# A change to a kernel

A Trainium2 kernel in raw Bass. Each change is traced through the code before it is run; then its result is given, and at the end why.

## The inputs

From the reference program:

~~~python
kernel_name = 'mk_adj_resnorm_d4_adj_512_0ef04c'
~~~

The reference program's inputs, by name, type and shape:

~~~text
x: float32 [128, 64, 512]
adj: float32 [128, 64, 64]
nodemask: bool [128, 64]
L0_gnn_W1: float32 [1024, 512]
L0_gnn_b1: float32 [1024]
L0_gnn_gamma: float32 [1024]
L0_gnn_beta: float32 [1024]
L0_gnn_W2: float32 [512, 1024]
L0_gnn_b2: float32 [512]
L1_gnn_w: float32 [512, 512]
L1_gnn_a: float32 [512]
L2_gnn_W1: float32 [512, 512]
L2_gnn_b1: float32 [512]
L2_gnn_W2: float32 [512, 512]
L2_gnn_b2: float32 [512]
L2_gnn_W3: float32 [512, 512]
L2_gnn_b3: float32 [512]
L3_gnn_W_qkv: float32 [512, 1536]
L3_gnn_W_out: float32 [512, 512]
L3_gnn_b_out: float32 [512]
~~~

## The kernel

This version passes the check below. Parts that the changes do not touch are left out, as marked.

~~~python
import itertools
import math
from contextlib import ExitStack
import concourse.bass as bass
from concourse import mybir
from concourse.alu_op_type import AluOpType as ALU
F32 = mybir.dt.float32
F32R = mybir.dt.float32r
U8 = mybir.dt.uint8
ACT = mybir.ActivationFunctionType
AX = mybir.AxisListType
P = 128
C = 64
D = 512
DH = 1024
CH = 4
EPS = 1e-5
TINY = 1.2e-38
KD, KH = D // P, DH // P
# ... lines 20 to 25 left out
def hypergraph_and_pairwise(nc, semaphores, x, adj, W1T, b1, gamma, beta, W2T, b2, w, wT, a, x2, slots, later):
    tiles = x.shape[0] * x.shape[1] // P
    iters = tiles // CH
    x_rows = x.rearrange("(t g) c d -> t (g c) d", g=P // C)
    adj_n = adj.rearrange("(t g) c e -> (g c) t e", g=P // C)
    adj_b = adj.rearrange("(t g) (a i) (b j) -> g b i t a j", g=P // C, a=2, b=2)
    adj_0 = adj.rearrange("(t g) c e -> g c t e", g=P // C)[:, 0, :, :]
    with ExitStack() as ctx:
        def sb(name, shape, dt=F32):
            return ctx.enter_context(nc.sbuf_tensor(name, shape, dt))
        def sem(name):
            semaphores.append(nc.alloc_semaphore(name))
            return semaphores[-1]
        W1h, W1l = sb("W1h", [P, KD, DH], F32R), sb("W1l", [P, KD, DH], F32R)
        W2h, W2l = sb("W2h", [P, KH, D], F32R), sb("W2l", [P, KH, D], F32R)
        Wh, Wl = sb("Wh", [P, KD, D], F32R), sb("Wl", [P, KD, D], F32R)
# ... lines 42 to 44 left out
        b2_all = sb("b2_all", [P, D])
        v_all = sb("v_all", [P, D])
        wa_all = sb("wa_all", [P, D])
        ubias = sb("ubias", [P, CH, D])
        gam = sb("gam", [P, KH])
        bet = sb("bet", [P, KH])
        a_col = sb("a_col", [P, KD])
        mhalf = sb("mhalf", [P, 1])
        An, AB, WB = (sb(name, [P, CH, C]) for name in ("An", "AB1", "WB"))
# ... lines 54 to 60 left out
        X = sb("X", [P, CH, D])
        Th, Tl = sb("Th", [P, CH, DH], F32R), sb("Tl", [P, CH, DH], F32R)
        R = sb("R", [P, CH, DH])
        sm = sb("sm", [P, CH, 40])
        VE, RS, S, RI, CI = range(5)
        MV, BN = 6, 8
        def col(c, k, n=1):
            return sm[:, c, k:k + n]
        ps = [ctx.enter_context(nc.psum_tensor(f"ps{c}", [P, 2, D], F32)) for c in range(CH)]
        halfs = (slice(0, C), slice(C, P))
# ... lines 71 to 73 left out
        def halves(c):
            return ps[c][:, :, 0:KD * C].rearrange("p g (k j) -> p k g j", k=KD)
        def by_graph(W, c, n=KD):
            return W[:, c, 0:n * P].rearrange("p (k g j) -> p k g j", k=n, g=2)
        consts_ok, ident0, b2_half = sem("consts_ok"), sem("ident0"), sem("b2_half")
        vec_in, split_hi, split_lo, v_ps, v_sb, wa_ps, wa_sb = map(sem, (
            "vec_in", "split_hi", "split_lo", "v_ps", "v_sb", "wa_ps", "wa_sb"))
        load_in = [sem(f"load_in{i}") for i in range(KH // 2 + KD + 2)]
        wT_in = sem("wT_in")
        later_in = sem("later_in")
        adj_in = sem("adj_in")
        x_in = [sem(f"x_in{c}") for c in range(CH)]
        x2_stored = [sem(f"x2_stored{c}") for c in range(CH)]
        (at_ok, ht_ok, cnt_ok, cntm_ok, binv_ok, hb_ok, hn_ok, hw_ok, dn_ok, dmx_ok, drec_ok, din_ok, h_ok,
# ... lines 88 to 90 left out
         af_ok, t3_ps, t3h, ri_ok, t3_sb, y3_ps, z2, bn3, mv3, ve3, rs3, x2_ok) = map(sem, (
            "at_ok ht_ok cnt_ok cntm_ok binv_ok hb_ok hn_ok hw_ok dn_ok dmx_ok drec_ok din_ok h_ok "
# ... lines 93 to 95 left out
            "af_ok t3_ps t3h ri_ok t3_sb y3_ps z2 bn3 mv3 ve3 rs3 x2_ok").split())
# ... lines 97 to 103 left out
        pieces = ([(W1v[:, k, :], slots[k], W1h[:, k, :], W1l[:, k, :], None) for k in range(KD)]
                  + [(W2v[:, k:k + 2, :], two(slots[KD + k // 2]), W2h[:, k:k + 2, :], W2l[:, k:k + 2, :], k) for k in range(0, KH, 2)]
                  + [(wv[:, k:k + 2, :], spare[k // 2], Wh[:, k:k + 2, :], Wl[:, k:k + 2, :], None) for k in (0, 2)])
        first_scaled, scaled_pieces = KD, KH // 2
        wT_raw = [two(slots[i])[:, k, :] for i in range(2) for k in range(2)]
        ORDER = order(
            "relu.3 y2.2 st1.3 rs1.3 gs.3 t3e.0 f.1 z1.2 t2.3 rs2.2 t3.1 t2e.3 x1.2 y3.0 z2.0 sb.2 t3e.1 y2.3 f.2 t3.2 h.0+ "
            "S.0+ t3e.2 z1.3 y3.1 cur.0+ z2.1 rs3.0 tx.0+ txe.0+ y3.2 rs2.3 cur.1+ x1.3 tx.1+ z2.2 x2.0 y1.0+ rs3.1 u.0+ sb.3 "
            "cur.2+ txe.1+ x2.1 f.3 relu.0+ tx.2+ st1.0+ txe.2+ y1.1+ rs1.0+ relu.1+ rs3.2 y1.2+ st1.1+ gs.0+ t3.3 t2.0+ u.1+ "
            "x2.2 rs1.1+ t3e.3 gs.1+ t2e.0+ relu.2+ st1.2+ t2.1+ t2e.1+ rs1.2+ cur.3+ u.2+ y3.3 gs.2+ y2.0+ tx.3+ z2.3 t2.2+ "
            "z1.0+ rs2.0+ y2.1+ x1.0+ rs3.3 txe.3+ x2.3 z1.1+ rs2.1+ sb.0+ t2e.2+ x1.1+ y1.3+ f.0+ sb.1+ u.3+ t3.0+")
# ... lines 115 to 118 left out
        START = PREP + START[:need_W2] + [("w", n, 1) for n in range(KD, len(pieces))] + START[need_W2:]
        ADJ_LOADS = 4 * CH + 3
        block = ctx.enter_context(nc.Block())
        @block.sync
        def _(sp):
            def load_adj(tile):
                for g in range(2):
                    for b in range(2):
                        for c in range(CH):
                            sp.dma_start(AB[g * C + b * C // 2:g * C + (b + 1) * C // 2, c, :].rearrange("p (a j) -> p a j", a=2),
                                         adj_b[g, b, :, bass.ds(tile + c, 1), :, :].rearrange("i t a j -> i (t a) j")).then_inc(adj_in, 16)
                sp.dma_start(An[:, :, :], adj_n[:, bass.ds(tile, CH), :]).then_inc(adj_in, 16)
                for g in range(2):
                    sp.dma_start(WB[halfs[g], :, :], adj_0[g, bass.ds(tile, CH), :].partition_broadcast(C)).then_inc(adj_in, 16)
            load_adj(0)
            for c in range(CH):
                sp.dma_start(X[:, c, :], x_rows[c]).then_inc(x_in[c], 16)
# ... lines 136 to 142 left out
            for n, (src, raw, _, _, _) in enumerate(pieces):
                sp.dma_start(raw, src).then_inc(load_in[n], 16)
            for i in range(2):
                sp.wait_ge(split_lo, i + 1)
                sp.dma_start(two(slots[i]), wTv[:, 2 * i:2 * i + 2, :]).then_inc(wT_in, 16)
            sp.wait_ge(wa_ps, 1)
            for n, src in enumerate(later):
                sp.wait_ge(split_lo, n + 1)
                sp.dma_start(two(slots[n]), src).then_inc(later_in, 16)
            def store(t0):
                for c in range(CH):
                    sp.wait_ge(x2_ok, t0 + (c + 1))
                    sp.dma_start(x2[bass.ds(t0 + c, 1)].rearrange("a r d -> (a r) d"), R[:, c, 0:D]).then_inc(x2_stored[c], 16)
            with sp.Fori(0, iters - 1) as it:
                t0 = sp.snap(it * CH)
                sp.wait_ge(h_ok, sp.snap(it + 1))
                load_adj(t0 + CH)
                for c in range(CH):
                    sp.wait_ge(z1, sp.snap(t0 + (c + 1)))
                    sp.dma_start(X[:, c, :], x_rows[bass.ds(t0 + (CH + c), 1)].rearrange("a r d -> (a r) d")).then_inc(x_in[c], 16)
                store(t0)
            store((iters - 1) * CH)
            sp.wait_ge(later_in, 16 * len(later))
            sp.wait_ge(adj_in, 16 * ADJ_LOADS * iters)
            for c in range(CH):
                sp.wait_ge(x2_stored[c], 16 * (iters + 1))
                sp.wait_ge(x_in[c], 16 * iters)
        @block.gpsimd
        def _(pool):
# ... lines 172 to 179 left out
            def alone(sem, value):
                pool.wait_ge(consts_ok, 3)
                pool.wait_ge(sem, value)
            def rstd(c, n, mv, ve, eps):
                alone(mv, n[c])
                pool.tensor_scalar(col(c, VE), col(c, MV + 1), eps, None, ALU.add).then_inc(ve, 1)
                pool.wait_ge(ve, n[c])
                return pool.tensor_tensor(col(c, RS), col(c, VE), mhalf[:, :], ALU.pow)
            def cur(c, n, each):
                alone(h_ok, each)
                pool.wait_ge(S_sb, each)
                pool.wait_ge(z2, n[c])
                pool.tensor_copy(CU[:, c, :], NX[:, c, :]).then_inc(cur_ok, 1)
            def u(c, n):
                pool.wait_ge(tx_ps, n[c])
                pool.wait_ge(bias_ok, n[c])
                pool.tensor_tensor(X[:, c, :], X[:, c, :], ubias[:, c, :], ALU.add).then_inc(u_ok, 1)
# ... lines 197 to 200 left out
            def rs_third(c, n):
                rstd(c, n, mv3, ve3, EPS).then_inc(rs3, 1)
            def steps(entries, it, reg):
                at, each = counts(it, reg), [reg(it + (a + 1)) for a in (0, 1)]
                for step, c, ahead in entries:
                    n = at[ahead]
                    if step == "cur":
                        cur(c, n, each[ahead])
# ... lines 209 to 217 left out
            with pool.Fori(0, iters - 1) as it:
                steps(ORDER, it, pool.to_reg)
            steps(END, iters - 1, number)
        @block.scalar
        def _(act):
            def evacuate_S(each, curs):
                act.wait_ge(S_ps, each)
# ... lines 225 to 232 left out
            def relu(c, n):
                act.wait_ge(b1_A, n[c])
                act.activation(R[:, c, 0:D], R[:, c, 0:D], ACT.Relu).then_inc(r_sbA, 1)
                act.wait_ge(b1_B, n[c])
                act.activation(R[:, c, D:DH], R[:, c, D:DH], ACT.Relu).then_inc(r_sbB, 1)
# ... lines 238 to 244 left out
            def f(c, n):
                act.wait_ge(sb_ps, n[c])
                for g, half in enumerate(halfs):
                    last = act.activation(Fp[half, c, :], psA[c][half, g * C:(g + 1) * C], ACT.Tanh, bias=sm[half, c, S:S + 1])
# ... lines 249 to 254 left out
            def w(i):
                _, raw, hi, _, scaled = pieces[i]
# ... lines 257 to 269 left out
            def steps(entries, it, reg):
                at, each = counts(it, reg), [reg(it + (a + 1)) for a in (0, 1)]
                for step, c, ahead in entries:
                    n = at[ahead]
                    if step == "w":
                        w(c)
                    if step == "S":
                        evacuate_S(each[ahead], None if entries is START else at[ahead - 1][CH - 1])
# ... lines 278 to 290 left out
            with act.Fori(0, iters - 1) as it:
                steps(ORDER, it, act.to_reg)
            steps(END, iters - 1, number)
        @block.vector
        def _(dve):
            def alone(sem, value):
                dve.wait_ge(consts_ok, 3)
                dve.wait_ge(sem, value)
            def h(each, loaded, curs):
                alone(adj_in, loaded)
                if curs:
                    dve.wait_ge(cur_ok, curs)
                dve.transpose(NX[:, :, 0:C], AB[:, :, :]).then_inc(at_ok, 1)
                dve.tensor_scalar(Hn[:, :, :], An[:, :, :], 0.0, None, ALU.not_equal).then_inc(hn_ok, 1)
                alone(at_ok, each)
                dve.tensor_scalar(HT[:, :, :], NX[:, :, 0:C], 0.0, None, ALU.not_equal).then_inc(ht_ok, 1)
                dve.reduce_sum(NX[:, :, RSA], An[:, :, :], AX.X)
                alone(ht_ok, each)
                dve.reduce_sum(CNT[:, :], HT[:, :, :], AX.X).then_inc(cnt_ok, 1)
                alone(cnt_ok, each)
                dve.tensor_scalar(CNTM[:, :], CNT[:, :], 1.0, None, ALU.max).then_inc(cntm_ok, 1)
                alone(cntm_ok, each)
                dve.reciprocal(BINV[:, :], CNTM[:, :]).then_inc(binv_ok, 1)
                alone(binv_ok, each)
                dve.tensor_tensor(HB[:, :, :], HT[:, :, :], BINV[:, :].unsqueeze(2).to_broadcast([P, CH, C]), ALU.mult).then_inc(hb_ok, 1)
                alone(hn_ok, each)
                dve.reduce_sum(DEG[:, :], Hn[:, :, :], AX.X)
                dve.tensor_tensor(WB[:, :, :], Hn[:, :, :], WB[:, :, :], ALU.mult).then_inc(hw_ok, 1)
                alone(hw_ok, each)
                dve.reduce_sum(DN[:, :], WB[:, :, :], AX.X).then_inc(dn_ok, 1)
                alone(dn_ok, each)
                dve.tensor_scalar(DMX[:, :], DN[:, :], TINY, None, ALU.max).then_inc(dmx_ok, 1)
                alone(dmx_ok, each)
                dve.reciprocal(DRC[:, :], DMX[:, :]).then_inc(drec_ok, 1)
                alone(drec_ok, each)
                dve.scalar_tensor_tensor(NX[:, :, DIN], DN[:, :], 0.0, DRC[:, :], ALU.is_gt, ALU.mult).then_inc(din_ok, 1)
                alone(din_ok, each)
# ... lines 328 to 332 left out
            def relu(c, n, stored):
                dve.wait_ge(r_psA, n[c])
                dve.wait_ge(x2_stored[c], stored)
                dve.scalar_tensor_tensor(R[:, c, 0:D], psA[c][:, :], cu(c, DIN), b1_all[:, 0:D], ALU.mult, ALU.add).then_inc(b1_A, 1)
                dve.wait_ge(r_psB, n[c])
                dve.scalar_tensor_tensor(R[:, c, D:DH], psB[c][:, :], cu(c, DIN), b1_all[:, D:DH], ALU.mult, ALU.add).then_inc(b1_B, 1)
            def u(c, n):
                dve.wait_ge(cur_ok, n[c])
                dve.scalar_tensor_tensor(ubias[:, c, :], v_all[:, :], cu(c, G1), b2_all[:, :], ALU.mult, ALU.add).then_inc(bias_ok, 1)
            def st1(c, n):
                dve.wait_ge(r_sbA, n[c])
                dve.bn_stats(col(c, BN, 6), R[:, c, 0:D])
                dve.wait_ge(r_sbB, n[c])
                dve.bn_stats(col(c, BN + 6, 6), R[:, c, D:DH]).then_inc(bn1, 1)
                alone(bn1, n[c])
                dve.bn_aggr(col(c, MV, 2), col(c, BN, 12)).then_inc(mv1, 1)
                alone(mv1, n[c])
# ... lines 350 to 357 left out
            def stats(c, n, bn, mv):
                dve.bn_stats(col(c, BN, 6), R[:, c, 0:D]).then_inc(bn, 1)
                alone(bn, n[c])
                dve.bn_aggr(col(c, MV, 2), col(c, BN, 6)).then_inc(mv, 1)
            def z_first(c, n):
                dve.wait_ge(y2_ps, n[c])
                dve.wait_ge(u_ok, n[c])
                dve.scalar_tensor_tensor(R[:, c, 0:D], psA[c][:, :], cu(c, DINH), X[:, c, :], ALU.mult, ALU.add).then_inc(z1, 1)
                dve.wait_ge(z1, n[c])
                stats(c, n, bn2, mv2)
            def x1(c, n):
                dve.wait_ge(rs2, n[c])
                dve.tensor_scalar(R[:, c, D:DH], R[:, c, 0:D], col(c, MV), col(c, RS), ALU.subtract, ALU.mult).then_inc(x1_ok, 1)
                dve.wait_ge(x1_ok, n[c])
                dve.tensor_tensor_reduce(R[:, c, 0:D], R[:, c, D:DH], wa_all[:, :], 1.0, 0.0, ALU.mult, ALU.add,
# ... lines 373 to 378 left out
            def t3e(c, n):
                dve.wait_ge(t3h, n[c])
                for g, half in enumerate(halfs):
                    last = dve.reciprocal(sm[half, c, RI:RI + 1], ps[c][half, g, KD * C:KD * C + 1])
# ... lines 383 to 386 left out
            def z_second(c, n, after):
                dve.wait_ge(y3_ps, n[c])
                dve.wait_ge(t3_sb, n[c])
                dve.scalar_tensor_tensor(R[:, c, 0:D], psA[c][:, :], col(c, CI), R[:, c, D:DH], ALU.mult, ALU.add).then_inc(z2, 1)
                dve.wait_ge(z2, after[c])
                stats(c, n, bn3, mv3)
            def x2_norm(c, n):
                dve.wait_ge(rs3, n[c])
                dve.tensor_scalar(R[:, c, 0:D], R[:, c, 0:D], col(c, MV), col(c, RS), ALU.subtract, ALU.mult).then_inc(x2_ok, 1)
            dve.wait_ge(consts_ok, 3)
            def w(i):
                _, raw, hi, lo, scaled = pieces[i]
# ... lines 399 to 401 left out
                if scaled is None:
                    dve.tensor_tensor(lo, raw, hi.bitcast(F32), ALU.subtract).then_inc(split_lo, 1)
                else:
# ... lines 405 to 408 left out
                    last.then_inc(split_lo, 1)
# ... lines 410 to 413 left out
                if i == len(pieces) - 1:
                    dve.wait_ge(split_lo, i + 1)
            def steps(entries, it, reg):
                at, stored = counts(it, reg), [reg(it * 16 + 16 * (a + 1)) for a in (0, 1)]
                each, loaded = [reg(it + (a + 1)) for a in (0, 1)], [reg(it * (16 * ADJ_LOADS) + 16 * ADJ_LOADS * (a + 1)) for a in (0, 1)]
                for step, c, ahead in entries:
                    n = at[ahead]
                    if step == "w":
                        w(c)
                    if step == "h":
                        h(each[ahead], loaded[ahead], None if entries is START else at[ahead - 1][CH - 1])
                    if step == "txe":
                        txe(c, n)
                    if step == "relu":
                        relu(c, n, stored[ahead])
# ... lines 429 to 442 left out
                    if step == "z2":
                        z_second(c, n, at[ahead + 1])
                    if step == "x2":
# ... lines 446 to 448 left out
            with dve.Fori(0, iters - 1) as it:
                steps(ORDER, it, dve.to_reg)
            steps(END, iters - 1, number)
        @block.tensor
        def _(pe):
            pe.wait_ge(consts_ok, 3)
            def alone(sem, value):
                pe.wait_ge(consts_ok, 3)
                pe.wait_ge(sem, value)
# ... lines 458 to 463 left out
            def adjacency(each, n):
                alone(hb_ok, each)
# ... lines 466 to 470 left out
            def mix(c, rows, M, n):
                for k in range(n):
                    for q in (slice(0, C), slice(C, P)):
                        for g, bank in ((slice(0, C), psA[c]), (slice(C, P), psB[c])):
                            mm = pe.matmul(bank[q, k * C:(k + 1) * C], rows[g, k * P + q.start:k * P + q.stop], M[g, :],
                                           start=True, stop=True)
                return mm
            def project(out, c, k, Rh, Rl):
                terms = []
                for j in range(k):
                    f = slice(j * P, (j + 1) * P)
                    terms += three(Th[:, c, f], Tl[:, c, f], Rh(j), Rl(j))
                return products(out, terms)
            def tx(c, n, loaded):
                alone(cur_ok, n[c])
                pe.wait_ge(x_in[c], loaded)
                pe.wait_ge(z2, n[c])
                mix(c, X[:, c, :], cu(c, C, C), KD).then_inc(tx_ps, 1)
            def y1(c, n):
                pe.wait_ge(t1_sb, n[c])
                for half, (ps, ready) in enumerate(((psA, r_psA), (psB, r_psB))):
                    h = slice(half * D, (half + 1) * D)
                    project(ps[c][:, :], c, KD, lambda j: W1h[:, j, h], lambda j: W1l[:, j, h]).then_inc(ready, 1)
            def t2(c, n):
                alone(rc_ok, n[c])
# ... lines 496 to 503 left out
            def t3(c, n):
                alone(af_ok, n[c])
                for g, half in enumerate(halfs):
                    pe.matmul(ps[c][half, g, KD * C:KD * C + 1], Fp[half, c, :], ones[half, 0:1], start=True, stop=True)
                mix(c, R[:, c, D:DH], Fp[:, c, :], KD).then_inc(t3_ps, 1)
            def y3(c, n):
                pe.wait_ge(t3_sb, n[c])
                project(psA[c][:, :], c, KD, lambda j: Wh[:, j, :], lambda j: Wl[:, j, :]).then_inc(y3_ps, 1)
            def w(i):
                if i == first_scaled - 1:
                    pe.wait_ge(split_lo, i + 1)
                v = i - first_scaled
                if 0 <= v < scaled_pieces:
                    pe.wait_ge(load_in[i], 16)
                    pe.wait_ge(vec_in, 5 * 16)
                    for k in range(2):
                        mm = pe.matmul(psB[CH - 1][:, :], bet[:, 2 * v + k:2 * v + k + 1].to_broadcast([P, P]), pieces[i][1][:, k, :],
                                       start=(v + k == 0), stop=(v == scaled_pieces - 1 and k == 1))
                    mm.then_inc(v_ps, 1)
                if v == scaled_pieces - 1:
                    pe.wait_ge(wT_in, 2 * 16)
                    pe.wait_ge(v_sb, 1)
                    products(psB[CH - 1][:, :], [(a_col[:, k:k + 1].to_broadcast([P, P]), wT_raw[k]) for k in range(KD)]).then_inc(wa_ps, 1)
                if i == len(pieces) - 1:
                    pe.wait_ge(split_lo, len(pieces))
                    pe.wait_ge(wa_sb, 1)
            def steps(entries, it, reg):
                at = counts(it, reg)
                each, x_loaded = [reg(it + (a + 1)) for a in (0, 1)], [reg(it * 16 + 16 * (a + 1)) for a in (0, 1)]
                for step, c, ahead in entries:
                    n = at[ahead]
                    if step == "w":
                        w(c)
                    if step == "S":
                        adjacency(each[ahead], n)
                    if step == "tx":
                        tx(c, n, x_loaded[ahead])
# ... lines 541 to 553 left out
            with pe.Fori(0, iters - 1) as it:
                steps(ORDER, it, pe.to_reg)
            steps(END, iters - 1, number)
HEADS, DHEAD = 8, 64
# ... lines 558 to 562 left out
def convolutions_and_attention(nc, semaphores, x2, adj, mask_rows, mask_cols, E, AA, QK, slots, b1, b2, b3, Wqkv, bout, out):
    tiles = x2.shape[0]
    iters = tiles // CH
    out_rows = out.rearrange("(t g) c d -> t (g c) d", g=P // C)
    adj_t = adj.rearrange("(t g) c e -> t c g e", g=P // C)
    adj_b = adj.rearrange("(t g) (a i) (b j) -> g b i t a j", g=P // C, a=2, b=2)
    with ExitStack() as ctx:
        def sb(name, shape, dt=F32):
            return ctx.enter_context(nc.sbuf_tensor(name, shape, dt))
        def sem(name):
            semaphores.append(nc.alloc_semaphore(name))
            return semaphores[-1]
        W1hl, W2hl, W3hl, WO = [(sb(f"hi{i}", [P, KD, D], F32R), sb(f"lo{i}", [P, KD, D], F32R)) for i in range(4)]
        GW = [W1hl, W2hl, W3hl]
        WQh, WQl = sb("WQh", [P, KD, 3, D], F32R), sb("WQl", [P, KD, 3, D], F32R)
        ident = sb("ident2", [P, P])
        b1_all, b2_all, b3_all, bout_all = (sb(f"bias{i}_all", [P, D]) for i in range(4))
        mhalf = sb("mhalf2", [P, 1])
        ln_ld = sb("ln_ld", [P, 1])
        A = sb("A2", [P, CH, 2, C])
        AB, AT = sb("AB", [P, CH, C]), sb("AT", [P, CH, C])
        mrow = sb("mrow", [P, CH, 2, C], U8)
        mcol = sb("mcol", [P, 2, CH], U8)
        mcf = sb("mcf", [P, 2, CH])
        MM, BT = sb("MM", [P, CH, 2, C]), sb("BT", [P, CH, 2, C])
# ... lines 588 to 593 stand in the diff
        sm = sb("sm2", [P, CH, 64])
        MC, VE, RS = range(3)
        MV, BN, NMX, NB, SUM, REC, RLA = 4, 8, 16, 24, 32, 40, 48
        def col(c, k, n=1):
            return sm[:, c, k:k + n]
        ps = [ctx.enter_context(nc.psum_tensor(f"qs{c}", [P, 2, D], F32)) for c in range(CH)]
# ... lines 600 to 621 stand in the diff
        pieces = [(hi[:, k:k + 2, :], lo[:, k:k + 2, :]) for hi, lo in (W1hl, W2hl, W3hl, WO) for k in (0, 2)]
        pieces = [(raw, hi, lo) for raw, (hi, lo) in zip(raw2, pieces)]
        raw_qkv = [W.rearrange(pattern) for W, pattern in ((E[:, 0:2, :, :], "p c h j -> p (c h j)"), (E[:, 2:4, :, :], "p c h j -> p (c h j)"),
                                                           (AA[:, :, :, :], "p c h j -> p (c h j)"), (QK[:, :, :], "p k j -> p (k j)"))]
        raw_qkv = [W[:, 0:3 * D] for W in raw_qkv]
        by_head = [W.rearrange("p (h i d) -> p h i d", i=3, d=DHEAD) for W in raw_qkv]
        qkv_parts = [[W[:, k, :, :].rearrange("p i (h d) -> p h i d", d=DHEAD) for W in (WQh, WQl)] for k in range(KD)]
# ... lines 629 to 635 stand in the diff
        def pair_counts(it, reg):
            return [[reg(it * 2 + (a * 2 + p + 1)) for p in range(2)] for a in (0, 1)]
        MASK_LOADS = 2 * CH + 1 + 4
# ... lines 639 to 650 stand in the diff
                        sp.dma_start(A[y * C:(y + 1) * C, c, :, :], adj_t[bass.ds(tile + c, 1)].rearrange("a c g e -> (a c) g e"))\
                            .then_inc(masks_in, 16)
                sp.dma_start(mrow[:, :, :, :], mask_rows[bass.ds(tile, CH)].rearrange("t (g j) -> (t g j)", g=2).partition_broadcast(P))\
                    .then_inc(masks_in, 16)
                for y in range(2):
                    for g in range(2):
# ... lines 657 to 673 stand in the diff
                sp.wait_ge(x4_ok, t0 + (c + 1))
# ... lines 675 to 695 stand in the diff
        @block.gpsimd
        def _(pool):
            pool.memset(ident[:, :], 0.0).then_inc(ident0, 1)
            pool.wait_ge(ident0, 1)
            pool.affine_select(out=ident[:, :], in_=ident[:, :], compare_op=ALU.not_equal, fill=1.0, base=0,
                               pattern=[[-1, P]], channel_multiplier=1).then_inc(consts_ok, 1)
            pool.memset(mhalf[:, :], -0.5).then_inc(consts_ok, 1)
            pool.memset(ln_ld[:, :], LN_LD).then_inc(consts_ok, 1)
            def alone(sem, value):
                pool.wait_ge(consts_ok, 3)
                pool.wait_ge(sem, value)
            def rstd(c, n, ve):
                alone(ve, n[c])
                return pool.tensor_tensor(col(c, RS), col(c, VE), mhalf[:, :], ALU.pow)
            def cm(n, loaded):
                alone(masks_in, loaded)
                pool.tensor_copy(mcf[:, :, :], mcol[:, :, :]).then_inc(mc_ok, 1)
                alone(mc_ok, n)
                pool.wait_ge(row_ok, n)
                pool.tensor_tensor(MM[:, :, :, :], MM[:, :, :, :], mcf[:, :, :].rearrange("p g c -> p c g").unsqueeze(3).to_broadcast([P, CH, 2, C]), ALU.mult)\
                    .then_inc(mm_ok, 1)
                pool.tensor_scalar(BT[:, :, :, :], A[:, :, :, :], LG, None, ALU.mult).then_inc(bt3, 1)
                alone(mm_ok, n)
                alone(exp_adj, n)
                pool.tensor_scalar(BS[:, :, :, :], MM[:, :, :, :], MASKED, -MASKED, ALU.mult, ALU.add).then_inc(bs_ok, 1)
                pool.wait_ge(bt3, n)
                pool.tensor_tensor(Cm[:, :, :, :], Cm[:, :, :, :], BT[:, :, :, :], ALU.add).then_inc(cm2, 1)
                pool.wait_ge(cm2, n)
                pool.tensor_tensor(Cm[:, :, :, :], Cm[:, :, :, :], MM[:, :, :, :], ALU.mult).then_inc(cm_ok, 1)
            def steps(entries, it, reg):
                at = counts(it, reg)
                each = [reg(it + (a + 1)) for a in (0, 1)]
                loaded = [reg(it * (16 * MASK_LOADS) + 16 * MASK_LOADS * (a + 1)) for a in (0, 1)]
                for step, c, ahead in entries:
                    n = at[ahead]
                    if step == "cm":
                        cm(each[ahead], loaded[ahead])
                    if step == "rs3":
                        rstd(c, n, ve3).then_inc(rs3, 1)
                    if step == "rs4":
                        rstd(c, n, ve4).then_inc(rs4, 1)
            steps(START, -1, number)
            with pool.Fori(0, iters - 1) as it:
                steps(ORDER, it, pool.to_reg)
            steps(END, iters - 1, number)
        def T(W, c):
            return W[:, :, c * P:(c + 1) * P]
        def by_chunk(ps):
            return ps[:, :].rearrange("p (k j) -> p k j", k=KD)
        def EH(c):
            return E[:, c, 0:HEADS // 2, :].rearrange("p h (g j) -> p (h g) j", g=2)
        def E4(c):
            return E[:, c, 0:HEADS // 2, :].rearrange("p (x n) r -> p x n r", x=2)
        def AV(c):
            return AA[:, c % 2, 0:HEADS // 2, :].rearrange("p h r -> p (h r)")
# ... lines 751 to 759 left out
        def _(act):
            def steps(entries, it, reg):
                at = counts(it, reg)
                pair, each = pair_counts(it, reg), [reg(it + (a + 1)) for a in (0, 1)]
                loaded = [reg(it * (16 * MASK_LOADS) + 16 * MASK_LOADS * (a + 1)) for a in (0, 1)]
                for step, c, ahead in entries:
                    n = at[ahead]
                    if step in ("t0", "t1", "t2"):
                        i = int(step[1])
                        act.wait_ge(t_ps[i], n[c])
                        act.copy(by_graph(Th, c), halves(c)).then_inc(th[i], 1)
                    if step in ("g0", "g1"):
                        i = int(step[1])
                        act.wait_ge(b_ok[i], n[c])
                        act.activation(H[:, c, :], H[:, c, :], ACT.Relu).then_inc(g_sb[i], 1)
                    if step == "cm":
                        act.wait_ge(masks_in, loaded[ahead])
                        if entries is not START:
                            act.wait_ge(attn_ok, at[ahead - 1][CH - 1])
                        act.copy(MM[:, :, :, :], mrow[:, :, :, :]).then_inc(row_ok, 1)
                        act.activation(Cm[:, :, :, :], A[:, :, :, :], ACT.Exp, bias=ln_ld[:, :], scale=-1.0).then_inc(exp_adj, 1)
# ... lines 781 to 783 left out
                    if step == "v":
                        act.wait_ge(v_ps, n[c])
                        act.copy(H[:, c, :], psB[c][:, :]).then_inc(v_sb, 1)
                    if step == "qk":
                        for b in (0, 2):
                            act.wait_ge(qk_ps[b], pair[ahead][c])
                            act.copy(QK[:, 2 * b:2 * b + 2, :], by_pair(bank(c, b))).then_inc(qk_sb[b], 1)
                    if step == "sm":
                        act.wait_ge(nb_ok, n[c])
                        for h in range(HEADS):
# ... lines 794 to 796 left out
                    if step == "ta":
                        act.wait_ge(ta_psA, n[c])
                        act.copy(AV(c)[:, 0:2 * P], psA[c][:, 0:2 * P]).then_inc(ta_sbA, 1)
                    if step == "av":
                        act.wait_ge(av_ps, n[c])
                        act.copy(by_graph(Th, c), halves(c)).then_inc(avh, 1)
            for raw_piece, hi, _ in pieces:
                act.copy(hi, raw_piece).then_inc(split_hi, 1)
            for k in range(KD):
# ... lines 806 to 808 left out
            with act.Fori(0, iters - 1) as it:
                steps(ORDER, it, act.to_reg)
            steps(END, iters - 1, number)
        @block.vector
        def _(dve):
            dve.wait_ge(consts_ok, 3)
            dve.wait_ge(bias_in, 4 * 16)
            for n, (raw_piece, hi, lo) in enumerate(pieces):
                dve.wait_ge(split_hi, n + 1)
                dve.tensor_tensor(lo, raw_piece, hi.bitcast(F32), ALU.subtract).then_inc(split_lo, 1)
            for k, (hi, lo) in enumerate(qkv_parts):
                dve.wait_ge(split_hi, len(pieces) + k + 1)
                dve.tensor_tensor(lo, by_head[k], hi.bitcast(F32), ALU.subtract).then_inc(split_lo, 1)
            def alone(sem, value):
                dve.wait_ge(consts_ok, 3)
                dve.wait_ge(sem, value)
            def rest(lo, ps, hi):
                return dve.tensor_tensor(lo, ps, hi.bitcast(F32), ALU.subtract)
            def stats(src, c, n, bn, mv, ve):
                dve.bn_stats(col(c, BN, 6), src).then_inc(bn, 1)
                alone(bn, n[c])
                dve.bn_aggr(col(c, MV, 2), col(c, BN, 6)).then_inc(mv, 1)
                alone(mv, n[c])
                dve.tensor_scalar(col(c, VE), col(c, MV + 1), EPS, None, ALU.add).then_inc(ve, 1)
            def steps(entries, it, reg):
# ... lines 834 to 847 stand in the diff
                        rest(by_graph(Tl, c), halves(c), by_graph(Th, c)).then_inc(t_sb[i], 1)
                    if step in ("g0", "g1"):
                        i = int(step[1])
# ... lines 851 to 858 stand in the diff
                    if step == "z3":
                        dve.wait_ge(g_ps[2], n[c])
                        dve.wait_ge(b3_ok, n[c])
                        dve.tensor_tensor(X[:, c, :], psB[c][:, :], X[:, c, :], ALU.add).then_inc(z3, 1)
                        dve.wait_ge(z3, n[c])
                        stats(X[:, c, :], c, n, bn3, mv3, ve3)
                    if step == "x3":
                        dve.wait_ge(rs3, n[c])
                        dve.tensor_scalar(X[:, c, :], X[:, c, :], col(c, MV), col(c, RS), ALU.subtract, ALU.mult).then_inc(x3_ok, 1)
                    if step == "xp":
                        dve.wait_ge(xph, n[c])
                        rest(T(Tl, c), by_chunk(psA[c]), T(Th, c)).then_inc(xp_sb, 1)
                    if step == "qk":
                        for b in (1, 3):
                            dve.wait_ge(qk_ps[b], pair[ahead][c])
                            dve.tensor_copy(QK[:, 2 * b:2 * b + 2, :], by_pair(bank(c, b))).then_inc(qk_sb[b], 1)
                    if step == "s":
                        alone(bs_ok, each[ahead])
                        dve.wait_ge(s_ps, n[c])
                        dve.tensor_tensor(E4(c), scores(c), over_heads(BS, c), ALU.add).then_inc(sbs_ok, 1)
                        dve.wait_ge(sbs_ok, n[c])
                        dve.tensor_reduce(col(c, NMX, HEADS), EH(c), AX.X, ALU.max).then_inc(max_ok, 1)
                        dve.wait_ge(max_ok, n[c])
                        dve.tensor_scalar(col(c, NB, HEADS), col(c, NMX, HEADS), -SCALE, None, ALU.mult).then_inc(nb_ok, 1)
                    if step == "sm":
                        dve.wait_ge(ex_ok, n[c])
                        dve.reciprocal(col(c, REC, HEADS), col(c, SUM, HEADS)).then_inc(rec_ok, 1)
                        dve.wait_ge(rec_ok, n[c])
                        dve.tensor_scalar(col(c, RLA, HEADS), col(c, REC, HEADS), LA, None, ALU.mult).then_inc(rla_ok, 1)
                        dve.wait_ge(rla_ok, n[c])
                        dve.tensor_tensor(EH(c), EH(c), col(c, RLA, HEADS).unsqueeze(2).to_broadcast([P, HEADS, C]), ALU.mult)\
                            .then_inc(soft_ok, 1)
                        dve.wait_ge(soft_ok, n[c])
                        dve.wait_ge(cm_ok, each[ahead])
                        dve.tensor_tensor(E4(c), E4(c), over_heads(Cm, c), ALU.add).then_inc(attn_ok, 1)
                    if step == "ta":
                        dve.wait_ge(ta_psB, n[c])
                        dve.tensor_copy(AV(c)[:, 2 * P:4 * P], psB[c][:, 0:2 * P]).then_inc(ta_sbB, 1)
                    if step == "av":
                        dve.wait_ge(avh, n[c])
                        rest(by_graph(Tl, c), halves(c), by_graph(Th, c)).then_inc(av_sb, 1)
                    if step == "z4":
                        dve.wait_ge(wo_ps, n[c])
                        dve.wait_ge(bo_ok, n[c])
                        dve.wait_ge(out_stored[c % 2], stored[ahead][c // 2])
                        dve.tensor_tensor(Z[:, c % 2, :], psA[c][:, :], X[:, c, :], ALU.add).then_inc(z4, 1)
                        dve.wait_ge(z4, n[c])
                        stats(Z[:, c % 2, :], c, n, bn4, mv4, ve4)
                    if step == "x4":
                        dve.wait_ge(rs4, n[c])
# ... lines 909 to 911 left out
            with dve.Fori(0, iters - 1) as it:
                steps(ORDER, it, dve.to_reg)
            steps(END, iters - 1, number)
        @block.tensor
        def _(pe):
            pe.wait_ge(consts_ok, 3)
            def alone(sem, value):
                pe.wait_ge(consts_ok, 3)
                pe.wait_ge(sem, value)
            def products(out, terms):
                for i, (lhsT, rhs) in enumerate(terms):
                    mm = pe.matmul(out, lhsT, rhs, start=i == 0, stop=i == len(terms) - 1)
                return mm
            def three(lh, ll, rh, rl):
                return [(lh, rh), (lh, rl), (ll, rh)]
            def project(out, c, W):
                terms = []
                for k in range(KD):
                    terms += three(T(Th, c)[:, k, :], T(Tl, c)[:, k, :], W[0][:, k, :], W[1][:, k, :])
                return products(out, terms)
            def steps(entries, it, reg):
                at = counts(it, reg)
                pair, x_loaded = pair_counts(it, reg), [reg(it * 16 + 16 * (a + 1)) for a in (0, 1)]
                each = [reg(it + (a + 1)) for a in (0, 1)]
                for step, c, ahead in entries:
                    n = at[ahead]
# ... lines 938 to 948 stand in the diff
                                    mm = pe.matmul(half[q, k * C:(k + 1) * C], rows[g, k * P + q.start:k * P + q.stop], AT[g, c, :],
                                                   start=True, stop=True)
                        mm.then_inc(t_ps[i], 1)
                    if step in ("g0", "g1", "g2"):
                        i = int(step[1])
                        pe.wait_ge(t_sb[i], n[c])
                        project(psB[c][:, :], c, GW[i]).then_inc(g_ps[i], 1)
                    if step == "xp":
                        pe.wait_ge(x3_ok, n[c])
                        for k in range(KD):
                            mm = pe.transpose(psA[c][:, k * P:(k + 1) * P], X[:, c, k * P:(k + 1) * P], ident[:, :])
                        mm.then_inc(xp_ps, 1)
                    if step == "v":
                        pe.wait_ge(xp_sb, n[c])
                        project(psB[c][:, :], c, (WQh[:, :, 2, :], WQl[:, :, 2, :])).then_inc(v_ps, 1)
                    if step == "qk":
                        pe.wait_ge(v_sb, n[2 * c + 1])
                        cols = slice(2 * c * P, (2 * c + 2) * P)
                        for b in range(4):
                            for m in range(2):
                                i, f = divmod((2 * b + m) * P, D)
                                terms = []
                                for k in range(KD):
# ... lines 972 to 974 left out
                    if step == "s":
                        for b in range(4):
                            alone(qk_sb[b], pair[ahead][c // 2])
                        for n_, g, y, x in itertools.product(range(2), repeat=4):
                            m, rows_g = 2 * n_ + y, slice((c % 2 * 2 + g) * C, (c % 2 * 2 + g + 1) * C)
                            mm = pe.matmul(ps[c][y * C:(y + 1) * C, x, (n_ * 2 + g) * C:(n_ * 2 + g + 1) * C],
                                           QK[x * C:(x + 1) * C, m, rows_g], QK[x * C:(x + 1) * C, KD + m, rows_g], start=True, stop=True)
                        mm.then_inc(s_ps, 1)
                    if step == "ta":
# ... lines 984 to 988 left out
                    if step == "av":
                        alone(ta_sbA, n[c])
                        pe.wait_ge(ta_sbB, n[c])
                        for n_, y, g, x in itertools.product(range(2), repeat=4):
                            h, rows_g = 4 * n_ + 2 * y + x, slice(g * C, (g + 1) * C)
                            mm = pe.matmul(ps[c][x * C:(x + 1) * C, g, (2 * n_ + y) * C:(2 * n_ + y + 1) * C],
                                           H[rows_g, c, h * DHEAD:(h + 1) * DHEAD],
                                           AA[rows_g, c % 2, x * 2 + n_, y * C:(y + 1) * C], start=True, stop=True)
                        mm.then_inc(av_ps, 1)
                    if step == "wo":
                        pe.wait_ge(av_sb, n[c])
                        project(psA[c][:, :], c, WO).then_inc(wo_ps, 1)
            pe.wait_ge(split_lo, len(pieces) + KD)
            steps(START, -1, number)
            with pe.Fori(0, iters - 1) as it:
                steps(ORDER, it, pe.to_reg)
            steps(END, iters - 1, number)
def kernel(**inputs):
# ... lines 1007 to 1026 left out
    x2 = nc.dram_tensor("x2", (tiles, P, d), F32, kind="Internal").ap()
    later = ("L2_W1", "L2_W2", "L2_W3", "L3_Wout")
    with ExitStack() as ctx:
        E = ctx.enter_context(nc.sbuf_tensor("E", [P, CH, HEADS, P], F32))
        AA = ctx.enter_context(nc.sbuf_tensor("AA", [P, 2, HEADS, P], F32))
        QK = ctx.enter_context(nc.sbuf_tensor("QK", [P, 2 * KD, 2 * P], F32))
        slots = ([E[:, i, :, :].rearrange("p h j -> p (h j)") for i in range(CH)]
                 + [AA[:, i, :, :].rearrange("p h j -> p (h j)") for i in range(2)]
                 + [QK[:, i * KD:(i + 1) * KD, :].rearrange("p k j -> p (k j)") for i in range(2)])
        semaphores = []
        hypergraph_and_pairwise(nc, semaphores, ap["x"], ap["adj"], ap["L0_W1T"], ap["L0_b1"], ap["L0_gamma"], ap["L0_beta"],
                                ap["L0_W2T"], ap["L0_b2"], ap["L1_w"], ap["L1_wT"], ap["L1_a"], x2, slots,
# ... lines 1039 to 1041 left out
        convolutions_and_attention(nc, [], x2, ap["adj"], ap["mask_rows"], ap["mask_cols"], E, AA, QK, slots,
# ... lines 1043 to 1045 left out
~~~

## The check

Each version is built for the chip and then run in the instruction-level simulator with its race detector on. The run must end, and the outputs must be finite and agree with the reference within bounds. A version can fail by a data race, a semaphore race, a deadlock, NaN or inf, wrong values, a read of memory that it has not written, or a refusal by the build. The simulator fills memory that was never written with NaN and refuses most reads of bytes that still belong to an earlier tile.

## Change 1, to the kernel above

~~~diff
--- before.py
+++ after.py
@@ -588,6 +588,7 @@
         BS = sb("BS", [P, CH, 2, C])
         Cm = sb("Cm", [P, CH, 2, C])
         X = sb("X2", [P, CH, D])
+        XN = sb("XN", [P, 2, D])
         H = sb("H", [P, CH, D])
         Th, Tl = sb("T2h", [P, KD, CH * P], F32R), sb("T2l", [P, KD, CH * P], F32R)
         Z = sb("Z", [P, 2, D])
@@ -600,22 +601,25 @@
         psA, psB = [ps[c][:, 0, :] for c in range(CH)], [ps[c][:, 1, :] for c in range(CH)]
         def halves(c):
             return ps[c][:, :, 0:KD * C].rearrange("p g (k j) -> p k g j", k=KD)
+        def xn(c):
+            return XN[:, c, :] if c < 2 else AA[:, 3 - c, HEADS // 2:HEADS, :].rearrange("p h j -> p (h j)")
         def by_graph(W, c):
             return W[:, :, c * P:(c + 1) * P].rearrange("p k (g j) -> p k g j", g=2)
         consts_ok, ident0, blocks0, bias_in, split_hi, split_lo = map(sem, (
             "consts_ok2", "ident02", "blocks0", "bias_in", "split_hi2", "split_lo2"))
         load_in = [sem(f"load2_in{i}") for i in range(KD)]
-        blocks_in = sem("blocks_in")
+        blocks_in = [sem(f"blocks_in{p}") for p in range(2)]
+        at_ok = [sem(f"at_ok2_{p}") for p in range(2)]
         masks_in = sem("masks_in")
         x_in = [sem(f"x2_in{c}") for c in range(CH)]
         out_stored = [sem(f"out_stored{i}") for i in range(2)]
         qk_ps, qk_sb = ([sem(f"{n}{b}") for b in range(4)] for n in ("qk_ps", "qk_sb"))
         b_ok = [sem(f"b_ok{i}") for i in range(2)]
         t_ps, th, t_sb, g_ps, g_sb = ([sem(f"{n}{i}") for i in range(3)] for n in ("t_ps", "th", "t_sb", "g_ps", "g_sb"))
-        (at_ok, mc_ok, row_ok, mm_ok, bs_ok, exp_adj, bt3, cm2, cm_ok, b3_ok, bo_ok, z3, bn3, mv3,
+        (mc_ok, row_ok, mm_ok, bs_ok, exp_adj, bt3, cm2, cm_ok, b3_ok, bo_ok, z3, bn3, mv3,
          ve3, rs3, x3_ok, xp_ps, xph, xp_sb, v_ps, v_sb, s_ps, sbs_ok, max_ok, nb_ok, ex_ok, rec_ok, rla_ok, soft_ok, attn_ok,
          ta_psA, ta_psB, ta_sbA, ta_sbB, av_ps, avh, av_sb, wo_ps, z4, bn4, mv4, ve4, rs4, x4_ok) = map(sem, (
-            "at_ok2 mc_ok row_ok mm_ok bs_ok exp_adj bt3 cm2 cm_ok b3_ok bo_ok z3 bn3_2 mv3_2 "
+            "mc_ok row_ok mm_ok bs_ok exp_adj bt3 cm2 cm_ok b3_ok bo_ok z3 bn3_2 mv3_2 "
             "ve3_2 rs3_2 x3_ok xp_ps xph xp_sb v_ps2 v_sb2 s_ps sbs_ok max_ok nb_ok ex_ok rec_ok rla_ok soft_ok attn_ok "
             "ta_psA ta_psB ta_sbA ta_sbB av_ps avh av_sb wo_ps z4 bn4 mv4 ve4 rs4 x4_ok").split())
         raw2 = [slot.rearrange("p (k n) -> p k n", k=2) for slot in slots]
@@ -629,7 +633,7 @@
         ORDER = order(
             "t2.1 x3.0 b3.3 t1.3 g1.2 xp.0 rs3.1 g1.3 g2.1 z3.1 t2.2 t2.3 v.0 x3.1 xp.1 rs3.2 g2.2 bo.0 rs3.3 z3.2 v.1 x3.2 "
             "g2.3 xp.2 z3.3 rs4.0 x3.3 qk.0 xp.3 v.2 v.3 s.0 bo.1 s.1 sm.0 bo.2 sm.1 qk.1 ta.0 rs4.1 ta.1 s.2 av.0 av.1 bo.3 "
-            "s.3 wo.0 wo.1 sm.2 z4.0 sm.3 ta.2 x4.0 cm.0+ ta.3 rs4.2 at.0+ av.2 z4.1 t0.0+ av.3 x4.1 wo.2 z4.2 g0.0+ rs4.3 "
+            "s.3 wo.0 wo.1 sm.2 z4.0 sm.3 ta.2 x4.0 cm.0+ ta.3 rs4.2 at.0+ at.1+ av.2 z4.1 t0.0+ av.3 x4.1 wo.2 z4.2 g0.0+ rs4.3 "
             "t0.1+ wo.3 b3.0+ t1.0+ z4.3 x4.2 t0.2+ b3.1+ x4.3 g0.1+ b3.2+ g1.0+ rs3.0+ t1.1+ t0.3+ g0.2+ g0.3+ t1.2+ t2.0+ "
             "g1.1+ g2.0+ z3.0+")
         START, END = [e for e in ORDER if e[2]], [e for e in ORDER if not e[2]]
@@ -639,12 +643,12 @@
         block = ctx.enter_context(nc.Block())
         @block.sync
         def _(sp):
-            def load_blocks(tile):
+            def load_blocks(tile, p):
                 for g in range(2):
                     for b in range(2):
-                        for c in range(CH):
+                        for c in (2 * p, 2 * p + 1):
                             sp.dma_start(AB[g * C + b * C // 2:g * C + (b + 1) * C // 2, c, :].rearrange("p (a j) -> p a j", a=2),
-                                         adj_b[g, b, :, bass.ds(tile + c, 1), :, :].rearrange("i t a j -> i (t a) j")).then_inc(blocks_in, 16)
+                                         adj_b[g, b, :, bass.ds(tile + c, 1), :, :].rearrange("i t a j -> i (t a) j")).then_inc(blocks_in[p], 16)
             def load_masks(tile):
                 for c in range(CH):
                     for y in range(2):
@@ -657,17 +661,22 @@
                         sp.dma_start(mcol[y * C:(y + 1) * C, g, :], mask_cols[g * C:(g + 1) * C, bass.ds(tile, CH)],
                                      allow_slow_non_contiguous=True).then_inc(masks_in, 16)
             def load_x(c, tile):
-                sp.dma_start(X[:, c, :], x2[bass.ds(tile, 1)].rearrange("a r d -> (a r) d")).then_inc(x_in[c], 16)
+                sp.dma_start(xn(c), x2[bass.ds(tile, 1)].rearrange("a r d -> (a r) d")).then_inc(x_in[c], 16)
             for dst, b in ((b1_all, b1), (b2_all, b2), (b3_all, b3), (bout_all, bout)):
                 sp.dma_start(dst[:, :], b.partition_broadcast(P)).then_inc(bias_in, 16)
             sp.wait_ge(consts_ok, 3)
-            load_blocks(0)
-            for c in range(CH):
+            for p in range(2):
+                load_blocks(0, p)
+            for c in range(2):
                 load_x(c, c)
             load_masks(0)
             for k in range(KD):
                 sp.wait_ge(split_lo, (4, 4, 6, 8)[k])
                 sp.dma_start(raw_qkv[k], Wqkv[k * P:(k + 1) * P, :]).then_inc(load_in[k], 16)
+                if k == 2:
+                    load_x(2, 2)
+            sp.wait_ge(split_lo, len(pieces) + KD - 1)
+            load_x(3, 3)
             for i in range(2):
                 sp.sem_inc(out_stored[i], 16)
             def store(c, t0):
@@ -675,21 +684,24 @@
                 sp.dma_start(out_rows[bass.ds(t0 + c, 1)].rearrange("a r d -> (a r) d"), Z[:, c % 2, :]).then_inc(out_stored[c % 2], 16)
             with sp.Fori(0, iters - 1) as it:
                 t0 = sp.snap(it * CH)
-                sp.wait_ge(at_ok, sp.snap(it + 1))
-                load_blocks(t0 + CH)
-                sp.wait_ge(cm_ok, sp.snap(it + 1))
-                load_masks(t0 + CH)
-                for c in range(CH):
-                    sp.wait_ge(z4, sp.snap(t0 + (c + 1)))
-                    load_x(c, t0 + (CH + c))
-                    if c:
-                        store(c - 1, t0)
-                store(CH - 1, t0)
+                for p in range(2):
+                    for c in (2 * p, 2 * p + 1):
+                        sp.wait_ge(t_ps[0], sp.snap(t0 + (c + 1)))
+                        sp.wait_ge(b3_ok, sp.snap(t0 + (c + 1)))
+                        load_x(c, t0 + (CH + c))
+                    sp.wait_ge(at_ok[p], sp.snap(it + 1))
+                    load_blocks(t0 + CH, p)
+                    if p == 0:
+                        sp.wait_ge(cm_ok, sp.snap(it + 1))
+                        load_masks(t0 + CH)
+                    for c in (2 * p, 2 * p + 1):
+                        store(c, t0)
             for c in range(CH):
                 store(c, (iters - 1) * CH)
             for c in range(CH):
                 sp.wait_ge(x_in[c], 16 * iters)
-            sp.wait_ge(blocks_in, 16 * 4 * CH * iters)
+            for p in range(2):
+                sp.wait_ge(blocks_in[p], 16 * 2 * CH * iters)
             sp.wait_ge(masks_in, 16 * MASK_LOADS * iters)
             for i in range(2):
                 sp.wait_ge(out_stored[i], 16 * (iters * CH // 2 + 1))
@@ -834,14 +846,17 @@
                 at = counts(it, reg)
                 pair, each = pair_counts(it, reg), [reg(it + (a + 1)) for a in (0, 1)]
                 stored = [[reg(it * 32 + (32 * a + 16 * (r + 1))) for r in range(2)] for a in (0, 1)]
-                blocks = [reg(it * (64 * CH) + 64 * CH * (a + 1)) for a in (0, 1)]
+                x_loaded = [reg(it * 16 + 16 * (a + 1)) for a in (0, 1)]
+                blocks = [reg(it * (32 * CH) + 32 * CH * (a + 1)) for a in (0, 1)]
                 for step, c, ahead in entries:
                     n = at[ahead]
                     if step == "at":
-                        alone(blocks_in, blocks[ahead])
+                        pair_c = slice(2 * c, 2 * c + 2)
+                        alone(blocks_in[c], blocks[ahead])
                         if entries is not START:
-                            dve.wait_ge(t_ps[2], at[ahead - 1][CH - 1])
-                        dve.transpose(AT[:, :, :].rearrange("p c i -> p (c i)"), AB[:, :, :].rearrange("p c i -> p (c i)")).then_inc(at_ok, 1)
+                            dve.wait_ge(t_ps[2], at[ahead - 1][2 * c + 1])
+                        dve.transpose(AT[:, pair_c, :].rearrange("p c i -> p (c i)"), AB[:, pair_c, :].rearrange("p c i -> p (c i)"))\
+                            .then_inc(at_ok[c], 1)
                     if step in ("t0", "t1", "t2"):
                         i = int(step[1])
                         dve.wait_ge(th[i], n[c])
@@ -851,8 +866,8 @@
                         dve.wait_ge(g_ps[i], n[c])
                         dve.tensor_tensor(H[:, c, :], psB[c][:, :], (b1_all, b2_all)[i][:, :], ALU.add).then_inc(b_ok[i], 1)
                     if step == "b3":
-                        dve.wait_ge(t_ps[0], n[c])
-                        dve.tensor_tensor(X[:, c, :], X[:, c, :], b3_all[:, :], ALU.add).then_inc(b3_ok, 1)
+                        dve.wait_ge(x_in[c], x_loaded[ahead])
+                        dve.tensor_tensor(X[:, c, :], xn(c), b3_all[:, :], ALU.add).then_inc(b3_ok, 1)
                     if step == "bo":
                         dve.wait_ge(xp_ps, n[c])
                         dve.tensor_tensor(X[:, c, :], X[:, c, :], bout_all[:, :], ALU.add).then_inc(bo_ok, 1)
@@ -938,11 +953,11 @@
                     if step in ("t0", "t1", "t2"):
                         i = int(step[1])
                         if i == 0:
-                            alone(at_ok, each[ahead])
+                            alone(at_ok[c // 2], each[ahead])
                             pe.wait_ge(x_in[c], x_loaded[ahead])
                         else:
                             alone(g_sb[i - 1], n[c])
-                        rows = (H if i else X)[:, c, :]
+                        rows = H[:, c, :] if i else xn(c)
                         for k in range(KD):
                             for q in (slice(0, C), slice(C, P)):
                                 for g, half in ((slice(0, C), psA[c]), (slice(C, P), psB[c])):
~~~

### Trace

1. Hunks, in order.
 - 588: adds SBUF `XN` [P,2,D], 4096 bytes per partition.
 - 600: adds `xn(c)`: `XN` slots 0/1 for c<2, `AA[:, 3-c, 4:8, :]` for c=2,3. `blocks_in` and `at_ok` become pairs.
 - 629: the order gains `at.1+` right after `at.0+`.
 - 639: `load_blocks(tile, p)` loads chunks 2p and 2p+1.
 - 657: `load_x` writes `xn(c)`; in the prologue the loads of x 2 and 3 move among the weight loads.
 - 675: the sync loop becomes two halves, each with x loads, block loads and stores; masks stay in half 0. The final waits change.
 - 834: `at` works on pair c of `AT`/`AB`, with 32*CH per trip.
 - 851: `b3` reads `xn(c)`, writes `X`, and waits on `x_in`.
 - 938: `t0` reads `xn(c)` and waits on `at_ok[c // 2]`.

2. Space and shape of `xn`. `XN` adds 4 KiB. `AA[:, 1, 4:8, :]` is 4*128 = 512 floats, which matches D. Each slice is contiguous per partition, so it is a legal DMA target, a legal matmul operand and a legal vector input.

3. Do the `AA` halves meet other users in steady state? `AV(c)` takes `AA[:, c % 2, 0:HEADS // 2, :]`, heads 0..3. The `av` matmul reads `AA[rows_g, c % 2, x * 2 + n_, ...]`, index at most 3. Heads 4..7 are not touched by any printed steady-state line.

4. Prologue use of `AA`. Slots 4 and 5 are `AA[:,0]` and `AA[:,1]`. `raw_qkv[2]` covers 1536 floats: all of `AA[:,0]`, then heads 0..3 of `AA[:,1]`. `load_x(2,2)` writes `AA[:,1,4:8]` after `split_lo` 6, when pieces 4 and 5 have been read by both engines, since the vector subtraction waits for `split_hi`. It is disjoint from `raw_qkv[2]`. `load_x(3,3)` writes `AA[:,0,4:8]` after `split_lo` reaches len(pieces)+3 = 8+3 = 11, which is the subtraction for k=2. That piece is finished by then. The parts for k=0 to k=2 need `load_in[0]` to `load_in[2]`, issued before this wait, so the count 11 is reachable.

5. `b3` without its `t_ps[0]` wait. Previously it overwrote what `t0` read; now `t0` reads `xn(c)` and `b3` writes `X`. Old users of `X[:, c]` are the transpose (`bo` waits on `xp_ps`) and `z4`, after which `dve.wait_ge(z4, n[c])` runs. In the order `z4.c` precedes `b3.c` of the next tile for each c: z4.0 before b3.0+, z4.1 before b3.1+, z4.2 before b3.2+, and z4.3 before the next trip's b3.3. Closed by those waits.

6. Reload of `xn(c)`. Sync waits for `t_ps[0]` >= t0+c+1 and `b3_ok` >= t0+c+1. Both counts rise in c order. PE matmuls complete in program order, so the last matmul's increment covers all the reads. Each `x_in[c]` has one DMA in flight, and both of its waiters have passed before the next increment.

7. Block counts. One pair load is 2*2*2 = 8 DMAs, 128 counts; `32*CH` = 128. START waits for 128 on each of `blocks_in[0]` and `blocks_in[1]`, both loaded before the loop. In ORDER with it=0, the ahead entry waits for 0 + 128*2 = 256. The final wait 16*2*CH*iters = 128*iters agrees.

8. `AT` overwrite: `t_ps[2]` >= `at[ahead-1][2*c+1]`, so pair 0 waits for chunk 1 and pair 1 for chunk 3. `t2.3` stands near the start of the trip, well ahead. The `AB` reload waits on `at_ok[p]` >= it+1, so its read is finished.

9. Can the second pair's blocks arrive in time for `at.1+`? Sync trip 0 in program order:
 - x loads 0 and 1: `t_ps[0]` >= 1 and 2, `b3_ok` >= 1 and 2; all met by START (t0.0+, t0.1+, b3.0+, b3.1+).
 - `at_ok[0]` >= 1: met; blocks of pair 0 are loaded, `blocks_in[0]` goes to 256.
 - `cm_ok` >= 1: met; masks are loaded.
 - `store(0, 0)`: waits for `x4_ok` >= 1.
 - `store(1, 0)`: `sp.wait_ge(x4_ok, t0 + (c + 1))` waits for `x4_ok` >= 2.
 - only then p=1: x loads 2 and 3, `at_ok[1]`, and `load_blocks(4, 1)`.

10. Vector trip 0 near the same point, from the printed order: "z4.0 ... x4.0 ... at.0+ at.1+ ... z4.1 ... x4.1". After `x4.0`, `x4_ok` is 1 and `store(0, 0)` goes. `at.0+` passes with 256. `at.1+` executes `alone(blocks_in[1], 256)` while `blocks_in[1]` is 128. The missing 128 come only from `load_blocks(4, 1)`, which sync reaches after `x4_ok` >= 2. That second count belongs to `x4.1`, which stands behind `at.1+` in the same vector stream. The body of `x4` after its `rs4` wait is left out, but the step is a vector one and its place is printed.

11. Could anything break the cycle? Only `load_blocks` increments `blocks_in[1]`, and START consumes the prologue load without a second one being issued. `store` sits inside `for p in range(2)`, so the stores of chunks 0 and 1 stand before the second half. The old loop loaded all the blocks at the top of the trip, after `at_ok` >= it+1 and before any store. The new loop places half of them behind `x4.1`. No timing changes this.

12. Trips. The cycle appears in trip 0 whenever the loop runs, that is for iters >= 2. The value of iters is in left-out lines; the x prefetch and the loop over iters-1 show it is meant to run. A middle trip would have the same shape: the load of blocks for it+1 waits on `x4_ok` >= 4*it+2. END has no ahead entries and is never reached.

13. Weighing. Buffer reuse in `AA`, the `X`/`xn` split and the semaphore totals close. The wait cycle between sync (`x4_ok` >= 2) and vector (`blocks_in[1]` >= 256) is certain on every schedule and is met in the first trip of the second phase, before any suspect value could reach a comparison. The forecast is a deadlock.

Verdict before the run: it deadlocks (chance of passing: 3 in 100).

### Result

The version deadlocked.

~~~text
DeadlockException: Deadlock detected!
simulate(): machine quiescent with 53 timeline(s) still parked — deadlock:
  core 0 I-2880: parked on SemWait { wait: SyncWait { sync_type: semaphore, id: 187, ant_name: Some("ve4"), wait_mode: sem_ge_reg, wait_value: None, wait_reg: Some("Pool_tmp_2842") }, receive_overhead_ns: 35 }
  core 0 I-3117: parked on SemWait { wait: SyncWait { sync_type: semaphore, id: 129, ant_name: Some("b_ok0"), wait_mode: sem_ge_reg, wait_value: None, wait_reg: Some("Activation_tmp_2994") }, receive_overhead_ns: 8 }
[cut]
~~~

## Trying a fix

Steps 9 to 11 found it. The printed waits fit: Pool parks on `ve4`, Activation on `b_ok0`, both incremented by vector steps behind `at.1+`; the message is then cut. The repair must put `load_blocks(t0 + CH, 1)` before `store(1, t0)`; moving the stores keeps `ORDER` intact.

~~~diff
--- before.py
+++ after.py
@@ -695,6 +695,6 @@
                         sp.wait_ge(cm_ok, sp.snap(it + 1))
                         load_masks(t0 + CH)
-                    for c in (2 * p, 2 * p + 1):
-                        store(c, t0)
+                for c in range(CH):
+                    store(c, t0)
             for c in range(CH):
                 store(c, (iters - 1) * CH)
~~~

Both halves of the loads now need only `START` work and the early `b3.3`, so `blocks_in[1]` can reach 256 before any store waits. Stores keep their order and number, and `z4.2` still gets its `out_stored` count from `store(0, t0)`. No total or space changes. The remaining risk is a race in the earlier `x` loads or the `AA` halves that the deadlock hid; the printed waits cover these, so a pass is likely. Chance of passing: 88 in 100.

The patched version passed the check.

The run confirms that the cycle is gone and no second fault hid behind it; the patched version was not run on a chip. The patch cures the fault. "must put" is too strong: `at.1+` behind `x4.1` would also break the cycle, untested.

## Why change 1 failed

The deciding rule is that a cycle of semaphore waits across in-order streams can never clear; it comes from the code. Before the change, one load of all blocks stood ahead of every store wait of the trip. The Trainium skill's page "Debugging Trainium Hangs" lists unsatisfiable semaphore waits as a cause of hangs, so a chip should hang too; not run.

The trace in hindsight. The forecast of a deadlock was right. Steps 9 and 10 decided it, and they hold. Recounted: 8 DMAs of 16 give 128 for each pair and trip, and the `split_lo` wait is 8+3 = 11. Step 2 left the space total open and step 10 the body of `x4`; the latter rested on left-out lines. The patched version keeps `XN`, the `AA` halves and the early x loads, so the build accepts the space and the simulator the reuse weighed in steps 2 to 6. That settles nothing about the chip.

To carry over. When a prefetch is split inside a queue that also waits for other work, check for each part that no wait before it depends on work queued behind that part's consumer.
